# A change to a kernel

A Trainium2 kernel in raw Bass. Each change is traced through the code before it is run; then its result is given, and at the end why.

## The inputs

From the reference program:

~~~python
kernel_name = 'mk_adaln_d1_jaxref_r4_e93ad5'
~~~

The reference program's inputs, by name, type and shape:

~~~text
L0_attn_x: float32 [4, 1024, 256]
L0_attn_W_q: float32 [256, 256]
L0_attn_b_q: float32 [256]
L0_attn_W_k: float32 [256, 256]
L0_attn_b_k: float32 [256]
L0_attn_W_v: float32 [256, 256]
L0_attn_b_v: float32 [256]
L0_attn_W_o: float32 [256, 256]
L0_attn_b_o: float32 [256]
L0_ffn_in_proj_w: float32 [768, 256]
L0_ffn_in_proj_b: float32 [768]
L0_ffn_out_proj_w: float32 [256, 256]
L0_ffn_out_proj_b: float32 [256]
L0_ffn_ln1_g: float32 [256]
L0_ffn_ln1_b: float32 [256]
L0_ffn_ln2_g: float32 [256]
L0_ffn_ln2_b: float32 [256]
L0_ffn_wg: float32 [256, 8]
L0_ffn_w1: float32 [8, 256, 1024]
L0_ffn_b1: float32 [8, 1024]
L0_ffn_w2: float32 [8, 1024, 256]
L0_ffn_b2: float32 [8, 256]
L0_c: float32 [4, 256]
L0_wmod: float32 [256, 1536]
~~~

## The kernel

This version passes the check below. Parts that the changes do not touch are left out, as marked.

~~~python
from contextlib import ExitStack, contextmanager
import concourse.bass as bass
from concourse import mybir
F32 = mybir.dt.float32
BF16 = mybir.dt.bfloat16
I32 = mybir.dt.int32
U32 = mybir.dt.uint32
ALU = mybir.AluOpType
ACT = mybir.ActivationFunctionType
AX = mybir.AxisListType
P = 128
B = 4
T = 1024
D = 256
KC = D // P
NT = T // P
TILES = B * NT
# ... lines 18 to 21 left out
HALF = 512
E = 8
# ... lines 24 to 26 left out
EPS = 1e-5
LOWEST = -3.0e38
# ... lines 29 to 35 left out
    def wait(self, sem, n=1):
        name = sem.name
        self.seen[name] = (sem, self.seen.get(name, (sem, 0))[1] + n)
        self.eng.wait_ge(sem, self.seen[name][1])
    @contextmanager
    def rounds(self, start, end):
        with self.eng.Fori(start, end) as i:
            before = dict(self.seen)
            yield i
            for name, (sem, n) in self.seen.items():
                more = n - before.get(name, (sem, 0))[1]
                if more:
                    self.eng.sem_inc(sem, -more)
            self.seen = {name: (sem, before.get(name, (sem, 0))[1]) for name, (sem, _) in self.seen.items()}
def fold_experts(nc, ins, hold):
    with ExitStack() as ctx:
        sb = lambda name, shape, dt=F32: ctx.enter_context(nc.sbuf_tensor(name, shape, dt))
        sem = lambda name: ctx.enter_context(nc.semaphore(name))
# ... lines 54 to 57 left out
        w12 = [sb(f"f_w12_{n}", [P, KC, D]) for n in range(2)]
        b12 = [sb(f"f_b12_{n}", [1, D]) for n in range(2)]
# ... lines 60 to 62 left out
        w_in = [sem("f_w_in0"), sem("f_w_in1")]
# ... lines 64 to 131 left out
def prepare(nc, ins, hold):
    x, c_t, wmod = ins["x"], ins["c_t"], ins["wmod"]
    with ExitStack() as ctx:
        sb = lambda name, shape, dt=F32: ctx.enter_context(nc.sbuf_tensor(name, shape, dt))
        sem = lambda name: ctx.enter_context(nc.semaphore(name))
# ... lines 137 to 141 left out
        rows = sb("p_rows", [B, 6, D])
# ... lines 143 to 146 left out
        x_in, w_in, c_in, out_done = sem("p_x_in"), sem("p_w_in"), sem("p_c_in"), sem("p_out")
        bn_done, var_ready, std_ready, stat_link = sem("p_bn"), sem("p_var"), sem("p_std"), sem("p_link")
# ... lines 149 to 267 left out
def attention(nc, ins, hold):
    x, scratch, x2_dram = ins["x"], hold["qk_scratch"], hold["x2"]
    mean_rstd1, mean_var2, ca1_sa = hold["mean_rstd1"], hold["mean_rstd2"], hold["ca1_sa"]
    with ExitStack() as ctx:
        sb = lambda name, shape, dt=F32: ctx.enter_context(nc.sbuf_tensor(name, shape, dt))
        ps = lambda name, shape: ctx.enter_context(nc.psum_tensor(name, shape, F32))
        sem = lambda name: ctx.enter_context(nc.semaphore(name))
# ... lines 275 to 277 left out
        ident, tri = sb("ident", [P, P]), sb("tri", [P, HALF])
# ... lines 279 to 282 left out
        stat = sb("stat", [P, NT, 2])
# ... lines 284 to 299 left out
        after = o_sb[:, 0:P]
# ... lines 301 to 307 left out
        w_in, c_in, x_in, ga_in, xg_in = sem("w_in"), sem("c_in"), sem("x_in"), sem("ga_in"), sem("xg_in")
# ... lines 309 to 320 left out
        o_out, x2_ready, x2_out, link, init = sem("o_out"), sem("x2_ready"), sem("x2_out"), sem("link"), sem("init")
# ... lines 322 to 348 left out
        def _(sp):
# ... lines 350 to 389 left out
            def one_round(r):
# ... lines 391 to 428 left out
        def _(pool):
# ... lines 430 to 458 left out
            def one_round(r):
                b = r.b
                pool.wait_ge(ga_in, 16 * b + 16)
                nc.gpsimd.tensor_tensor(gabo[:], ga[:], bo[:], ALU.mult).then_inc(xg_ready, 1)
                pool.wait_ge(xg_ready, 2 * b + (1 + FREE))
                pool.wait_ge(xg_in, 16 * b + 16)
                nc.gpsimd.tensor_tensor(xg[:], xg[:], gabo[:].unsqueeze(1).to_broadcast([P, NT, D]), ALU.add)\
                    .then_inc(xg_ready, 1)
                if r.last:
                    return
                for s in range(SLOTS):
                    times_sine(r, s)
                for s in range(SLOTS):
                    third_part(r, s)
                move_v(r)
# ... lines 474 to 483 left out
        def _(pe):
# ... lines 485 to 488 left out
            def project(r, n):
                bank_empty(pe, r, ("project", n))
                bank = bank_ps[:, r.turns["project", n] % 2, :]
                if n < TRANSPOSES:
                    half, k = divmod(n, KC)
                    pe.wait_ge(ln_done, r.following(NT, 4 * (half + 1) + FREE))
                    for i in range(4):
                        last = nc.tensor.transpose(bank[:, i * P:(i + 1) * P],
                                                   xn[:, 4 * half + i, k * P:(k + 1) * P], ident[:])
                    last.then_inc(bank_for_act, 1)
                elif n < TRANSPOSES + QK_USES:
                    half, s = divmod(n - TRANSPOSES, SLOTS)
                    if s == 0:
                        bank_moved(pe, r, ("project", 2 * half))
                        bank_moved(pe, r, ("project", 2 * half + 1))
                    for k in range(KC):
                        last = nc.tensor.matmul(bank, wqk[:, k, s * P:(s + 1) * P], ht[:, k, half * HALF:(half + 1) * HALF],
                                                start=(k == 0), stop=(k == KC - 1))
                    last.then_inc(bank_for_act, 1)
                else:
                    i = n - TRANSPOSES - QK_USES
                    for t in (2 * i, 2 * i + 1):
                        for k in range(KC):
                            last = nc.tensor.matmul(bank[:, (t % 2) * D:(t % 2 + 1) * D],
                                                    ht[:, k, t * P:(t + 1) * P], wv[:, k, :],
                                                    start=(k == 0), stop=(k == KC - 1))
                    last.then_inc(bank_for_dve, 1)
# ... lines 516 to 581 left out
            def one_round(r):
# ... lines 583 to 627 left out
        def _(act):
# ... lines 629 to 631 left out
            def projected(r, n):
                turn = r.turns["project", n]
                bank, read = bank_ps[:, turn % 2, :], bank_read[turn % 2]
                if n < TRANSPOSES:
                    half, k = divmod(n, KC)
                    c.wait(bank_for_act)
                    nc.scalar.activation(ht[:, k, half * HALF:(half + 1) * HALF], bank, ACT.Identity,
                                         bias=ca1_sa[:, 1, k, bass.ds(r.b + r.ahead, 1)],
                                         scale=ca1_sa[:, 0, k, bass.ds(r.b + r.ahead, 1)]).then_inc(read, 1)
                else:
# ... lines 642 to 645 left out
                    nc.scalar.activation(qk[:, s, half * HALF:(half + 1) * HALF], bank, ACT.Identity,
                                         bias=bqk[:, s:s + 1]).then_inc(read, 1)
# ... lines 648 to 664 left out
            def one_round(r):
# ... lines 666 to 708 left out
        def _(dve):
# ... lines 710 to 715 left out
            def hand_over(*instructions):
                for ins in instructions:
                    ins.then_inc(link, 1)
                c.wait(link, len(instructions))
            def norm(r, half):
                if half == 0:
                    hand_over(nc.vector.tensor_copy(stat[:], mean_rstd1[:, bass.ds(NT * r.b + NT * r.ahead, NT), :]))
                    dve.wait_ge(x_in, r.following(16, 16))
                    dve.wait_ge(x2_out, r.batch(16, SENT))
                for t in range(4 * half, 4 * half + 4):
                    nc.vector.tensor_scalar(xn[:, t, :], xb[:, t, :], stat[:, t, 0:1], stat[:, t, 1:2],
                                            ALU.subtract, ALU.mult).then_inc(ln_done, 1)
# ... lines 728 to 748 left out
            def chunk_maximum(r, slot, ch):
# ... lines 750 to 753 left out
                if diagonal:
                    ins = nc.vector.tensor_tensor_reduce(
                        out=junk[:, turn % 2, 0:keys], in0=bank_ps[:, turn % 2, 0:keys], in1=tri[:, HALF - keys:HALF],
                        scale=1.0, scalar=LOWEST, op0=ALU.add, op1=ALU.max, accum_out=mp[:, row, 0:1])
# ... lines 758 to 795 left out
            def one_round(r):
# ... lines 797 to 861 left out
def batch_attention(nc, ins, hold):
    with ExitStack() as ctx:
        sb = lambda name, shape, dt=F32: ctx.enter_context(nc.sbuf_tensor(name, shape, dt))
        sem = lambda name: ctx.enter_context(nc.semaphore(name))
        ps = lambda name, shape: ctx.enter_context(nc.psum_tensor(name, shape, F32))
        H2 = 4
        D2 = D // H2
        w_in, w_out, bias_in, bias_out = (sb("b_w_in", [P, KC, 3 * D]), sb("b_w_out", [P, KC, D]),
                                          sb("b_bias_in", [P, 3 * D]), sb("b_bias_out", [P, D]))
        cb1, sbb, ident = sb("b_cb1", [P, B, D]), sb("b_sb", [P, B, D]), sb("b_ident", [P, P])
        x2 = [sb(f"b_x2_{n}", [P, B, D]) for n in range(2)]
        h = [sb(f"b_h_{n}", [P, B, D]) for n in range(2)]
        hb = [sb(f"b_hb_{n}", [P, B, D]) for n in range(2)]
        h_t = sb("b_h_t", [P, KC, B * P])
        qkv = [sb(f"b_qkv_{n}", [P, B, 3 * D]) for n in range(2)]
        stat = [sb(f"b_stat_{n}", [P, B, 2]) for n in range(2)]
        prod = [sb(f"b_prod_{n}", [P, B, D]) for n in range(4)]
        score, top, pr, total = sb("b_score", [P, B, B, H2]), sb("b_top", [P, B, H2]), sb("b_pr", [P, B, B, H2]), sb("b_total", [P, B, H2])
        o, o_t = sb("b_o", [P, B, D]), sb("b_o_t", [P, KC, B * P])
        y = sb("b_y", [P, B, D])
        st6, st2 = sb("b_st6", [P, B, 6]), sb("b_st2", [P, B, 2])
        t_ps, qkv_ps, y_ps = ps("b_t_ps", [P, 2, HALF]), ps("b_qkv_ps", [P, 2, 2 * HALF]), ps("b_y_ps", [P, 2, HALF])
        mean_rstd2, mean_rstd3, y_all = hold["mean_rstd2"], hold["mean_rstd3"], hold["y_all"]
# ... lines 885 to 907 stand in the diff
            sp.sem_inc(x2_free, 2)
            for dst, src in ((w_in, "w_in"), (w_out, "w_out")):
                sp.dma_start(dst[:], ins[src].rearrange("(c p) n -> p c n", p=P)).then_inc(c_in, 16)
            for dst, src in ((bias_in, "b_in"), (bias_out, "b_out")):
                sp.dma_start(dst[:], ins[src].partition_broadcast(P)).then_inc(c_in, 16)
            sp.dma_start(ident[:], ins["ident"]).then_inc(c_in, 16)
            for dst, n in ((cb1, 2), (sbb, 3)):
                sp.dma_start(dst[:], hold["mod_rows"][n].partition_broadcast(P)).then_inc(c_in, 16)
            with c.rounds(0, PAIRS) as i:
                for n in range(2):
                    c.wait(x2_free)
                    for b in range(B):
                        sp.dma_start(x2[n][:, b, :], x2v[n][:, bass.ds(i, 1), b, :].rearrange("p o d -> p (o d)"))                          .then_inc(x2_in[n], 16)
        @block.tensor
# ... lines 922 to 928 stand in the diff
                        last = nc.tensor.transpose(t_ps[:, k, b * P:(b + 1) * P], h[n][:, b, k * P:(k + 1) * P], ident[:])
                    last.then_inc(t_full, 1)
                c.wait(t_read, 2)
                for b in range(B):
                    c.wait(qkv_read)
                    for lo, hi in ((0, HALF), (HALF, 3 * D)):
                        for k in range(KC):
# ... lines 936 to 942 stand in the diff
                    for b in range(B):
                        last = nc.tensor.transpose(y_ps[:, k, b * P:(b + 1) * P], o[:, b, k * P:(k + 1) * P], ident[:])
                    last.then_inc(o_full, 1)
                c.wait(o_read, 2)
                for u in range(2):
                    for b in (2 * u, 2 * u + 1):
                        for k in range(KC):
# ... lines 950 to 999 stand in the diff
            def hand_over(*instructions):
                for ins in instructions:
                    ins.then_inc(link, 1)
                c.wait(link, len(instructions))
            dve.sem_inc(y_copied, 1)
            hand_over(nc.vector.tensor_scalar(mean_rstd2[:, :, 1], mean_rstd2[:, :, 1], EPS, None, ALU.add))
            dve.sem_inc(var_ready, 1)
            c.wait(std_ready)
# ... lines 1008 to 1014 stand in the diff
                hand_over(*[nc.vector.scalar_tensor_tensor(h[n][:, b, :], x2[n][:, b, :], stat[n][:, b, 0:1], cb1[:, b, :],
                                                           ALU.subtract, ALU.mult) for b in range(B)])
                dve.sem_inc(x2_free, 1)
                hand_over(*[nc.vector.scalar_tensor_tensor(h[n][:, b, :], h[n][:, b, :], stat[n][:, b, 1:2], sbb[:, b, :],
# ... lines 1019 to 1032 stand in the diff
                                                        AX.X, ALU.add))
                    sums[-1].then_inc(link, 1)
                c.wait(link, B)
                hand_over(nc.vector.tensor_reduce(top[:], score[:].rearrange("p l m h -> p l h m"), AX.X, ALU.max))
# ... lines 1037 to 1042 stand in the diff
                hand_over(nc.vector.tensor_tensor(pr[:], pr[:], total[:].unsqueeze(2).to_broadcast([P, B, B, H2]), ALU.mult))
                dve.sem_inc(pr_for_pool, 1)
# ... lines 1045 to 1057 stand in the diff
                    c.wait(y_full)
# ... lines 1059 to 1071 stand in the diff
        sem = lambda name: ctx.enter_context(nc.semaphore(name))
        ps = lambda name, shape: ctx.enter_context(nc.psum_tensor(name, shape, F32))
        R = 4
        NR = TILES // R
        mean_rstd3, y_all = hold["mean_rstd3"], hold["y_all"]
        slots_in, slots_out = hold["slots_in"], hold["slots_out"]
        g1, b1, g2, b2 = (sb(f"e_{n}", [P, D]) for n in ("g1", "b1", "g2", "b2"))
        gb, gain, shift = sb("e_gb", [P, B, D]), sb("e_gain", [P, B, D]), sb("e_shift", [P, B, D])
        ident, wg = sb("e_ident", [P, P]), sb("e_wg", [P, KC, E])
        w12, b12 = sb("e_w12", [P, E, KC, D]), sb("e_b12", [P, E, D])
        order, upto, ones = sb("e_order", [P, E]), sb("e_upto", [P, P], BF16), sb("e_ones", [P, P], BF16)
        upto32 = sb("e_upto32", [P, P])
        stat = [sb(f"e_stat_{n}", [P, R, 2]) for n in range(2)]
        y1 = [sb(f"e_y1_{n}", [P, R, D]) for n in range(2)]
        y1_t = [sb(f"e_y1_t_{n}", [P, KC, R * P]) for n in range(2)]
        logits, expo = sb("e_logits", [P, TILES, E]), sb("e_expo", [P, TILES, E])
        top, gate, first, kept = sb("e_top", [P, TILES]), sb("e_gate", [P, TILES]), sb("e_first", [P, TILES]), sb("e_kept", [P, TILES])
        hot, hot16 = sb("e_hot", [P, TILES, E]), sb("e_hot16", [P, TILES, E], BF16)
        sums = [sb(f"e_sums_{n}", [P, TILES, E]) for n in range(2)]
        place, slot, to, frm = sb("e_place", [P, TILES]), sb("e_slot", [P, TILES]), sb("e_to", [P, TILES]), sb("e_from", [P, TILES])
        to_i, frm_i = sb("e_to_i", [P, TILES], I32), sb("e_from_i", [P, TILES], I32)
        rows = [sb(f"e_rows_{n}", [P, R, D]) for n in range(2)]
# ... lines 1094 to 1119 stand in the diff
            for dst, src in ((g1, "g1"), (b1, "ln1_b"), (g2, "g2"), (b2, "ln2_b"), (order, "order")):
                sp.dma_start(dst[:], ins[src].partition_broadcast(P)).then_inc(S["c_in"], 16)
            sp.dma_start(ident[:], ins["ident"]).then_inc(S["c_in"], 16)
            sp.dma_start(upto32[:], ins["upto"]).then_inc(S["c_in"], 16)
            sp.dma_start(wg[:], ins["wg"].rearrange("(c p) e -> p c e", p=P)).then_inc(S["c_in"], 16)
            sp.dma_start(gb[:], hold["mod_rows"][1].partition_broadcast(P)).then_inc(S["c_in"], 16)
# ... lines 1126 to 1146 stand in the diff
            pe.wait_ge(S["c_in"], CONSTS)
            with c.rounds(0, NR // 2):
                for n in range(2):
                    c.wait(S["y1_for_pe"])
                    for k in range(KC):
                        for t in range(R):
# ... lines 1153 to 1157 left out
                        for k in range(KC):
                            last = nc.tensor.matmul(p_ps[n][:, t * E:(t + 1) * E], y1_t[n][:, k, t * P:(t + 1) * P], wg[:, k, :],
                                                    start=(k == 0), stop=(k == KC - 1))
                    last.then_inc(S["logit_full"], 1)
            pe.wait_ge(S["init"], 2)
            c.wait(S["hot_ready"])
# ... lines 1164 to 1185 stand in the diff
            c.wait(S["var_ready"])
            nc.scalar.activation(mean_rstd3[:, :, 1], mean_rstd3[:, :, 1], ACT.Sqrt).then_inc(S["std_ready"], 1)
            act.sem_inc(S["logit_read"], 2)
            with c.rounds(0, NR // 2) as i:
                for n in range(2):
                    tiles = bass.ds(2 * R * i + R * n, R)
# ... lines 1192 to 1195 left out
                    nc.scalar.activation(y_all[:, tiles, :], y1[n][:], ACT.Copy).then_inc(S["y_kept"], 1)
                    c.wait(S["logit_full"])
                    nc.scalar.activation(logits[:, tiles, :].rearrange("p t e -> p (t e)"), p_ps[n][:, 0:R * E], ACT.Copy)\
                        .then_inc(S["logits_ready"], 1)
                    c.wait(S["logits_ready"])
                    act.sem_inc(S["logit_read"], 1)
# ... lines 1202 to 1223 stand in the diff
            nc.gpsimd.memset(ones[:], 1.0).then_inc(S["init"], 1)
            pool.wait_ge(S["c_in"], CONSTS)
            pool.wait_ge(S["init"], 1)
            nc.gpsimd.tensor_copy(upto[:], upto32[:]).then_inc(S["init"], 1)
            pool.wait_ge(S["init"], 2)
            nc.gpsimd.tensor_tensor(gain[:], gb[:], g2[:].unsqueeze(1).to_broadcast([P, B, D]), ALU.mult).then_inc(S["init"], 1)
# ... lines 1230 to 1235 stand in the diff
                    out=slots_in, out_offset=bass.IndirectOffsetOnAxis(ap=to_i[:, t:t + 1], axis=0),
                    in_=y_all[:, t, :], in_offset=None, bounds_check=E * CAP - 1, oob_is_err=False)\
# ... lines 1238 to 1252 stand in the diff
            def hand_over(*instructions):
                for ins_ in instructions:
                    ins_.then_inc(S["link"], 1)
                c.wait(S["link"], len(instructions))
            hand_over(nc.vector.tensor_scalar(mean_rstd3[:, :, 1], mean_rstd3[:, :, 1], EPS, None, ALU.add))
            dve.sem_inc(S["var_ready"], 1)
# ... lines 1259 to 1261 left out
            dve.sem_inc(S["y_kept"], 2)
# ... lines 1263 to 1272 left out
                    dve.sem_inc(S["y1_for_pe"], 1)
                    dve.sem_inc(S["y1_for_act"], 1)
# ... lines 1275 to 1279 left out
            dve.sem_inc(S["exp_in"], 1)
# ... lines 1281 to 1304 left out
                      nc.vector.tensor_scalar(frm[:], slot[:], float(E * CAP - 1), None, ALU.min))
            hand_over(nc.vector.tensor_copy(to_i[:], to[:]), nc.vector.tensor_copy(frm_i[:], frm[:]))
            dve.sem_inc(S["to_ready"], 1)
            dve.sem_inc(S["from_ready"], 1)
            c.wait(S["exp_out"])
            hand_over(nc.vector.tensor_reduce(gate[:], expo[:], AX.X, ALU.add))
# ... lines 1311 to 1316 stand in the diff
                for n in range(2):
                    c.wait(res_out[n], 16)
                    for u in range(2):
                        c.wait(S["res_full"])
                        hand_over(nc.vector.tensor_tensor(
                            res[n][:, 2 * u:2 * u + 2, :], p_ps[u][:].rearrange("p (t d) -> p t d", t=2),
                            b12[:, bass.ds(2 * i + n, 1), :].to_broadcast([P, 2, D]), ALU.add))
                        dve.sem_inc(S["res_read"], 1)
                    dve.sem_inc(S["res_ready"], 1)
# ... lines 1326 to 1365 stand in the diff
        dram = lambda name, shape, dt=F32: nc.dram_tensor(name, shape, dt, kind="Internal").ap()
        hold = {
            "mean_rstd1": sb("mean_rstd1", [P, TILES, 2]),
            "mean_rstd2": sb("mean_rstd2", [P, TILES, 2]),
            "ca1_sa": sb("ca1_sa", [P, 2, KC, B]),
# ... lines 1371 to 1383 left out
        hold["y_all"] = sb("y_all", [P, TILES, D])
# ... lines 1385 to 1445 left out
~~~

## The check

Each version is built for the chip and then run in the instruction-level simulator with its race detector on. The run must end, and the outputs must be finite and agree with the reference within bounds. A version can fail by a data race, a semaphore race, a deadlock, NaN or inf, wrong values, a read of memory that it has not written, or a refusal by the build. The simulator fills memory that was never written with NaN and refuses most reads of bytes that still belong to an earlier tile.

## Change 1, to the kernel above

~~~diff
--- before.py
+++ after.py
@@ -885,23 +885,24 @@
         c_in, y_done = sem("b_c_in"), sem("b_y_done")
         x2_in, x2_free = [sem("b_x2_in0"), sem("b_x2_in1")], sem("b_x2_free")
         var_ready, std_ready, h_for_pe, h_for_pool = sem("b_var"), sem("b_std"), sem("b_h_for_pe"), sem("b_h_for_pool")
+        h_free, hb_free, hb_made = sem("b_h_free"), sem("b_hb_free"), sem("b_hb_made")
         hb_ready, t_full, t_read = sem("b_hb_ready"), sem("b_t_full"), sem("b_t_read")
         qkv_full, qkv_out, qkv_read = sem("b_qkv_full"), sem("b_qkv_out"), sem("b_qkv_read")
-        qkv_ready, qkv_for_pool = sem("b_qkv_ready"), sem("b_qkv_for_pool")
+        qkv_for_pool = sem("b_qkv_for_pool")
+        qkv_ready, bias_added, prod_free = sem("b_qkv_ready"), sem("b_bias_added"), sem("b_prod_free")
         qk_product, pr_for_pool, v_product = sem("b_qk_product"), sem("b_pr_for_pool"), sem("b_v_product")
         exp_in, exp_out, o_ready, o_full, o_read = sem("b_exp_in"), sem("b_exp_out"), sem("b_o_ready"), sem("b_o_full"), sem("b_o_read")
         y_full, y_read, y_ready, y_copied, link = sem("b_y_full"), sem("b_y_read"), sem("b_y_ready"), sem("b_y_copied"), sem("b_link")
         block = ctx.enter_context(nc.Block())
         x2v = hold["x2"].rearrange("(b i n p) d -> n p i b d", b=B, n=2, p=P)
-        def schedule(c, front, back):
-            front(0, 0)
+        def schedule(c, one_round):
+            one_round(0, None, None, 1)
+            one_round(1, 0, None, 0)
             with c.rounds(0, PAIRS - 1) as i:
-                for n in range(2):
-                    front(2 * i + (n + 1), 1 - n)
-                    back(2 * i + n, n)
-            front(NT - 1, 1)
-            back(NT - 2, 0)
-            back(NT - 1, 1)
+                for this in (1, 2):
+                    one_round(2 * i + (this + 1), 2 * i + this, 2 * i + (this - 1), this % 2)
+            one_round(None, NT - 1, NT - 2, 1)
+            one_round(None, None, NT - 1, 0)
         @block.sync
         def _(sp):
             c = Counts(sp)
@@ -922,7 +923,7 @@
         def _(pe):
             c = Counts(pe)
             pe.wait_ge(c_in, 16 * 7)
-            def front(tile, n):
+            def project(n):
                 c.wait(h_for_pe)
                 for k in range(KC):
                     for b in range(B):
@@ -936,7 +937,7 @@
                             last = nc.tensor.matmul(qkv_ps[:, b % 2, lo:hi], h_t[:, k, b * P:(b + 1) * P],
                                                     w_in[:, k, lo:hi], start=(k == 0), stop=(k == KC - 1))
                     last.then_inc(qkv_full, 1)
-            def back(tile, n):
+            def output():
                 c.wait(y_read, 2)
                 c.wait(o_ready)
                 for k in range(KC):
@@ -950,50 +951,75 @@
                             last = nc.tensor.matmul(y_ps[:, u, (b % 2) * D:(b % 2 + 1) * D], o_t[:, k, b * P:(b + 1) * P],
                                                     w_out[:, k, :], start=(k == 0), stop=(k == KC - 1))
                     last.then_inc(y_full, 1)
-            schedule(c, front, back)
+            def one_round(after, this, before, n):
+                if after is not None:
+                    project(1 - n)
+                if this is not None:
+                    output()
+            schedule(c, one_round)
         @block.scalar
         def _(act):
             c = Counts(act)
             c.wait(var_ready)
             nc.scalar.activation(mean_rstd2[:, :, 1], mean_rstd2[:, :, 1], ACT.Sqrt).then_inc(std_ready, 1)
             act.sem_inc(qkv_read, 2)
-            def front(tile, n):
-                for k in range(KC):
-                    c.wait(t_full)
-                    nc.scalar.activation(h_t[:, k, :], t_ps[:, k, :], ACT.Copy).then_inc(t_read, 1)
-                for b in range(B):
-                    c.wait(qkv_full)
-                    nc.scalar.activation(qkv[n][:, b, :], qkv_ps[:, b % 2, 0:3 * D], ACT.Copy).then_inc(qkv_out, 1)
-            def back(tile, n):
-                c.wait(exp_in)
-                nc.scalar.activation(pr[:], score[:], ACT.Exp, scale=D2 ** -0.5).then_inc(exp_out, 1)
-                for k in range(KC):
-                    c.wait(o_full)
-                    nc.scalar.activation(o_t[:, k, :], y_ps[:, k, :], ACT.Copy).then_inc(o_read, 1)
-                c.wait(y_ready)
-                nc.scalar.activation(y_all[:].rearrange("p (b t) d -> p b t d", b=B)[:, :, bass.ds(tile, 1), :]
-                                     .rearrange("p b o d -> p b (o d)"), y[:], ACT.Copy).then_inc(y_copied, 1)
-            schedule(c, front, back)
+            def one_round(after, this, before, n):
+                if after is not None:
+                    for k in range(KC):
+                        c.wait(t_full)
+                        nc.scalar.activation(h_t[:, k, :], t_ps[:, k, :], ACT.Copy).then_inc(t_read, 1)
+                if this is not None:
+                    c.wait(exp_in)
+                    nc.scalar.activation(pr[:], score[:], ACT.Exp, scale=D2 ** -0.5).then_inc(exp_out, 1)
+                if before is not None:
+                    c.wait(y_ready)
+                    nc.scalar.activation(y_all[:].rearrange("p (b t) d -> p b t d", b=B)[:, :, bass.ds(before, 1), :]
+                                         .rearrange("p b o d -> p b (o d)"), y[:], ACT.Copy).then_inc(y_copied, 1)
+                if after is not None:
+                    for b in range(B):
+                        c.wait(qkv_full)
+                        nc.scalar.activation(qkv[1 - n][:, b, :], qkv_ps[:, b % 2, 0:3 * D], ACT.Copy).then_inc(qkv_out, 1)
+                        c.wait(qkv_out)
+                        act.sem_inc(qkv_read, 1)
+                        act.sem_inc(qkv_for_pool, 1)
+                if this is not None:
+                    for k in range(KC):
+                        c.wait(o_full)
+                        nc.scalar.activation(o_t[:, k, :], y_ps[:, k, :], ACT.Copy).then_inc(o_read, 1)
+            schedule(c, one_round)
         @block.gpsimd
         def _(pool):
             c = Counts(pool)
             pool.wait_ge(c_in, 16 * 7)
-            def front(tile, n):
-                c.wait(h_for_pool)
-                nc.gpsimd.tensor_tensor(hb[n][:], h[n][:], bias_out[:].unsqueeze(1).to_broadcast([P, B, D]), ALU.add)                    .then_inc(hb_ready, 1)
-                for b in range(B):
-                    c.wait(qkv_out)
-                    nc.gpsimd.tensor_tensor(qkv[n][:, b, :], qkv[n][:, b, :], bias_in[:], ALU.add).then_inc(qkv_ready, 1)
-                    pool.sem_inc(qkv_read, 1)
-            def back(tile, n):
-                c.wait(qkv_for_pool)
-                nc.gpsimd.tensor_tensor(prod[3][:], qkv[n][:, 3:4, 0:D].to_broadcast([P, B, D]), qkv[n][:, :, D:2 * D],
-                                        ALU.mult).then_inc(qk_product, 1)
-                c.wait(pr_for_pool)
-                nc.gpsimd.tensor_tensor(prod[3][:].rearrange("p m (h d) -> p m h d", h=H2),
-                                        qkv[n][:, :, 2 * D:3 * D].rearrange("p m (h d) -> p m h d", h=H2),
-                                        pr[:, 3, :, :].unsqueeze(3).to_broadcast([P, B, H2, D2]), ALU.mult)                    .then_inc(v_product, 1)
-            schedule(c, front, back)
+            def one_round(after, this, before, n):
+                if this is not None:
+                    c.wait(prod_free, 2)
+                    for l in (2, 3):
+                        nc.gpsimd.tensor_tensor(prod[l][:], qkv[n][:, l:l + 1, 0:D].to_broadcast([P, B, D]),
+                                                qkv[n][:, :, D:2 * D], ALU.mult).then_inc(qk_product, 1)
+                if after is not None:
+                    c.wait(h_for_pool)
+                    c.wait(hb_free)
+                    nc.gpsimd.tensor_tensor(hb[1 - n][:], h[1 - n][:], bias_out[:].unsqueeze(1).to_broadcast([P, B, D]), ALU.add)\
+                        .then_inc(hb_made, 1)
+                    c.wait(hb_made)
+                    pool.sem_inc(h_free, 1)
+                    pool.sem_inc(hb_ready, 1)
+                if this is not None:
+                    c.wait(pr_for_pool)
+                    for l in (2, 3):
+                        nc.gpsimd.tensor_tensor(prod[l][:].rearrange("p m (h d) -> p m h d", h=H2),
+                                                qkv[n][:, :, 2 * D:3 * D].rearrange("p m (h d) -> p m h d", h=H2),
+                                                pr[:, l, :, :].unsqueeze(3).to_broadcast([P, B, H2, D2]), ALU.mult)\
+                            .then_inc(v_product, 1)
+                if after is not None:
+                    for b in range(B):
+                        c.wait(qkv_for_pool)
+                        nc.gpsimd.tensor_tensor(qkv[1 - n][:, b, :], qkv[1 - n][:, b, :], bias_in[:], ALU.add)\
+                            .then_inc(bias_added, 1)
+                    c.wait(bias_added, B)
+                    pool.sem_inc(qkv_ready, 1)
+            schedule(c, one_round)
         @block.vector
         def _(dve):
             c = Counts(dve)
@@ -1008,7 +1034,11 @@
             hand_over(nc.vector.reciprocal(mean_rstd2[:, :, 1], mean_rstd2[:, :, 1]))
             dve.wait_ge(c_in, 16 * 7)
             dve.sem_inc(y_read, 2)
-            def front(tile, n):
+            dve.sem_inc(h_free, 2)
+            dve.sem_inc(hb_free, 2)
+            dve.sem_inc(prod_free, 2)
+            def norm(tile, n):
+                c.wait(h_free)
                 hand_over(nc.vector.tensor_copy(stat[n][:], mean_rstd2[:].rearrange("p (b t) s -> p b t s", b=B)
                                                 [:, :, bass.ds(tile, 1), :].rearrange("p b o s -> p b (o s)")))
                 c.wait(x2_in[n], 64)
@@ -1019,14 +1049,13 @@
                                                            ALU.mult, ALU.add) for b in range(B)])
                 dve.sem_inc(h_for_pe, 1)
                 dve.sem_inc(h_for_pool, 1)
-            def back(tile, n):
-                c.wait(qkv_ready, B)
-                dve.sem_inc(qkv_for_pool, 1)
+            def attend(n):
+                c.wait(qkv_ready)
                 hand_over(*[nc.vector.tensor_tensor(prod[l][:], qkv[n][:, l:l + 1, 0:D].to_broadcast([P, B, D]),
-                                                    qkv[n][:, :, D:2 * D], ALU.mult) for l in range(3)])
+                                                    qkv[n][:, :, D:2 * D], ALU.mult) for l in range(2)])
                 sums = []
                 for l in range(B):
-                    if l == 3:
+                    if l >= 2:
                         c.wait(qk_product)
                     sums.append(nc.vector.tensor_reduce(score[:, l, :, :].rearrange("p m h -> p (m h)"),
                                                         prod[l][:].rearrange("p m (h d) -> p (m h) d", h=H2),
@@ -1037,6 +1066,7 @@
                 hand_over(nc.vector.tensor_tensor(score[:], score[:], top[:].unsqueeze(2).to_broadcast([P, B, B, H2]),
                                                   ALU.subtract))
                 dve.sem_inc(exp_in, 1)
+            def weigh(n):
                 c.wait(exp_out)
                 hand_over(nc.vector.tensor_reduce(total[:], pr[:].rearrange("p l m h -> p l h m"), AX.X, ALU.add))
                 hand_over(nc.vector.reciprocal(total[:], total[:]))
@@ -1045,13 +1075,16 @@
                 hand_over(*[nc.vector.tensor_tensor(prod[l][:].rearrange("p m (h d) -> p m h d", h=H2),
                                                     qkv[n][:, :, 2 * D:3 * D].rearrange("p m (h d) -> p m h d", h=H2),
                                                     pr[:, l, :, :].unsqueeze(3).to_broadcast([P, B, H2, D2]), ALU.mult)
-                            for l in range(3)])
-                c.wait(v_product)
-                hand_over(*[nc.vector.tensor_tensor(prod[l][:, 0:2, :], prod[l][:, 0:2, :], prod[l][:, 2:4, :], ALU.add)
-                            for l in range(B)])
+                            for l in range(2)])
+                pairs = lambda l: nc.vector.tensor_tensor(prod[l][:, 0:2, :], prod[l][:, 0:2, :], prod[l][:, 2:4, :], ALU.add)
+                hand_over(pairs(0), pairs(1))
+                c.wait(v_product, 2)
+                hand_over(pairs(2), pairs(3))
                 hand_over(*[nc.vector.tensor_tensor(o[:, l, :], prod[l][:, 0, :], prod[l][:, 1, :], ALU.add)
                             for l in range(B)])
                 dve.sem_inc(o_ready, 1)
+                dve.sem_inc(prod_free, 2)
+            def output(tile, n):
                 c.wait(y_copied)
                 c.wait(hb_ready)
                 for u in range(2):
@@ -1059,13 +1092,23 @@
                     nc.vector.tensor_tensor(y[:, 2 * u:2 * u + 2, :], y_ps[:, u, :].rearrange("p (b d) -> p b d", b=2),
                                             hb[n][:, 2 * u:2 * u + 2, :], ALU.add).then_inc(y_done, 1)
                 c.wait(y_done, 2)
+                dve.sem_inc(hb_free, 1)
                 dve.sem_inc(y_read, 2)
                 dve.sem_inc(y_ready, 1)
                 hand_over(*[nc.vector.bn_stats(st6[:, b, :], y[:, b, :]) for b in range(B)])
                 hand_over(*[nc.vector.bn_aggr(st2[:, b, :], st6[:, b, :]) for b in range(B)])
                 hand_over(nc.vector.tensor_copy(mean_rstd3[:].rearrange("p (b t) s -> p b t s", b=B)
                                                 [:, :, bass.ds(tile, 1), :].rearrange("p b o s -> p b (o s)"), st2[:]))
-            schedule(c, front, back)
+            def one_round(after, this, before, n):
+                if after is not None:
+                    norm(after, 1 - n)
+                if this is not None:
+                    attend(n)
+                if before is not None:
+                    output(before, 1 - n)
+                if this is not None:
+                    weigh(n)
+            schedule(c, one_round)
 def experts(nc, ins, hold):
     with ExitStack() as ctx:
         sb = lambda name, shape, dt=F32: ctx.enter_context(nc.sbuf_tensor(name, shape, dt))
@@ -1094,26 +1137,27 @@
         rows_t = [sb(f"e_rows_t_{n}", [P, KC, R * P]) for n in range(2)]
         res = [sb(f"e_res_{n}", [P, R, D]) for n in range(2)]
         got = sb("e_got", [P, TILES, D])
-        st6, mr4 = sb("e_st6", [P, R, 6]), sb("e_mr4", [P, TILES, 2])
-        x2 = [sb(f"e_x2_{n}", [P, R, D]) for n in range(2)]
-        fin = [sb(f"e_fin_{n}", [P, R, D]) for n in range(2)]
+        st6, mr4 = sb("e_st6", [P, R, 6]), [sb(f"e_mr4_{n}", [P, R, 2]) for n in range(2)]
+        minus = [sb(f"e_minus_{n}", [P, R]) for n in range(2)]
+        x2 = sb("e_x2", [P, TILES, D])
+        z, zn = [sb(f"e_z_{n}", [P, R, D]) for n in range(2)], [sb(f"e_zn_{n}", [P, R, D]) for n in range(2)]
         t_ps = [ps(f"e_t_ps{n}", [P, KC, HALF]) for n in range(2)]
         p_ps = [ps(f"e_p_ps{n}", [P, HALF]) for n in range(2)]
         q_ps = [ps(f"e_q_ps{n}", [P, HALF]) for n in range(2)]
-        names = ("c_in", "w_in", "link", "var_ready", "std_ready", "y1_for_pe", "y1_for_act", "y1_free", "t_full", "t_read",
+        names = ("c_in", "link", "var_ready", "std_ready", "y1_for_pe", "y1_for_act", "y1_free", "t_full", "t_read",
                  "logit_full", "logit_read", "logits_ready", "exp_in", "exp_out", "hot_ready", "count_ready", "to_ready",
                  "from_ready", "scattered", "rows_free", "rows_t_ready", "res_full", "res_read", "res_ready",
-                 "all_out", "gain_ready", "z_ready", "xb_ready", "x2_free", "fin_ready", "init", "y_kept", "all_y")
+                 "all_out", "x2_in", "xb_ready", "z_ready", "z_normal", "zn_free", "scaled", "fin_ready", "fin_for_sp",
+                 "init", "y_kept", "all_y", "w_in", "rstd_ready")
         S = {n: sem("e_" + n) for n in names}
         rows_in, res_out = [sem("e_rows_in0"), sem("e_rows_in1")], [sem("e_res_out0"), sem("e_res_out1")]
-        x2_in, fin_out = [sem("e_x2_in0"), sem("e_x2_in1")], [sem("e_fin_out0"), sem("e_fin_out1")]
+        fin_out = sem("e_fin_out")
         gathered = sem("e_gathered")
         block = ctx.enter_context(nc.Block())
-        CONSTS = 16 * 12
+        CONSTS, WEIGHTS = 16 * 9, 16 * 3
         slots_v = slots_in.rearrange("(i n t p) d -> n p i t d", n=2, t=R, p=P)
         res_v = slots_out.rearrange("(i n t p) d -> n p i t d", n=2, t=R, p=P)
-        x2_v = hold["x2"].rearrange("(b n t p) d -> n p b t d", n=2, t=R, p=P)
-        out_v = hold["out"].rearrange("(b n t p) d -> n p b t d", n=2, t=R, p=P)
+        out_v = hold["out"].rearrange("(t p) d -> p t d", p=P)
         @block.sync
         def _(sp):
             c = Counts(sp)
@@ -1126,21 +1170,20 @@
             for h in range(2):
                 e = E // 2
                 sp.dma_start(w12[:, h * e:(h + 1) * e, :, :], hold["w12"].rearrange("(e c p) n -> p e c n", c=KC, p=P)
-                             [:, h * e:(h + 1) * e, :, :]).then_inc(S["c_in"], 16)
-            sp.dma_start(b12[:], hold["b12"].partition_broadcast(P)).then_inc(S["c_in"], 16)
+                             [:, h * e:(h + 1) * e, :, :]).then_inc(S["w_in"], 16)
+            sp.dma_start(b12[:], hold["b12"].partition_broadcast(P)).then_inc(S["w_in"], 16)
+            sp.dma_start(x2[:], hold["x2"].rearrange("(t p) d -> p t d", p=P)).then_inc(S["x2_in"], 16)
             sp.sem_inc(S["rows_free"], 2)
-            sp.sem_inc(S["x2_free"], 2)
             sp.wait_ge(S["scattered"], 16 * TILES)
             with c.rounds(0, E // 2) as i:
                 for n in range(2):
                     c.wait(S["rows_free"])
                     sp.dma_start(rows[n][:], slots_v[n][:, bass.ds(i, 1), :, :].rearrange("p o t d -> p (o t) d"))\
                       .then_inc(rows_in[n], 16)
-            with c.rounds(0, B) as b:
-                for n in range(2):
-                    c.wait(S["x2_free"])
-                    sp.dma_start(x2[n][:], x2_v[n][:, bass.ds(b, 1), :, :].rearrange("p o t d -> p (o t) d"))\
-                      .then_inc(x2_in[n], 16)
+            for r in range(NR):
+                c.wait(S["fin_for_sp"])
+                sp.dma_start(out_v[:, R * r:R * (r + 1), :], x2[:, R * r:R * (r + 1), :]).then_inc(fin_out, 16)
+            sp.wait_ge(fin_out, 16 * NR)
         @block.tensor
         def _(pe):
             c = Counts(pe)
@@ -1164,22 +1207,31 @@
             flat = hot16[:].rearrange("p t e -> p (t e)")
             nc.tensor.matmul(q_ps[0][:, 0:TILES * E], upto[:], flat, start=True, stop=True)
             nc.tensor.matmul(q_ps[1][:, 0:TILES * E], ones[:], flat, start=True, stop=True).then_inc(S["count_ready"], 1)
-            with c.rounds(0, E // 2) as i:
+            def transpose_rows(n):
+                c.wait(rows_in[n], 16)
+                for k in range(KC):
+                    for t in range(R):
+                        last = nc.tensor.transpose(t_ps[n][:, k, t * P:(t + 1) * P], rows[n][:, t, k * P:(k + 1) * P], ident[:])
+                    last.then_inc(S["t_full"], 1)
+            def multiply(expert, n):
+                c.wait(S["t_read"], KC)
+                for u in range(2):
+                    c.wait(S["res_read"])
+                    for t in (2 * u, 2 * u + 1):
+                        for k in range(KC):
+                            last = nc.tensor.matmul(p_ps[u][:, (t % 2) * D:(t % 2 + 1) * D], rows_t[n][:, k, t * P:(t + 1) * P],
+                                                    w12[:, bass.ds(expert, 1), k, :].rearrange("p o n -> p (o n)"),
+                                                    start=(k == 0), stop=(k == KC - 1))
+                    last.then_inc(S["res_full"], 1)
+            pe.wait_ge(S["w_in"], WEIGHTS)
+            transpose_rows(0)
+            with c.rounds(0, E // 2 - 1) as i:
                 for n in range(2):
-                    c.wait(rows_in[n], 16)
-                    for k in range(KC):
-                        for t in range(R):
-                            last = nc.tensor.transpose(t_ps[n][:, k, t * P:(t + 1) * P], rows[n][:, t, k * P:(k + 1) * P], ident[:])
-                        last.then_inc(S["t_full"], 1)
-                    c.wait(S["t_read"], KC)
-                    c.wait(S["res_read"], 2)
-                    for u in range(2):
-                        for t in (2 * u, 2 * u + 1):
-                            for k in range(KC):
-                                last = nc.tensor.matmul(p_ps[u][:, (t % 2) * D:(t % 2 + 1) * D], rows_t[n][:, k, t * P:(t + 1) * P],
-                                                        w12[:, bass.ds(2 * i + n, 1), k, :].rearrange("p o n -> p (o n)"),
-                                                        start=(k == 0), stop=(k == KC - 1))
-                        last.then_inc(S["res_full"], 1)
+                    transpose_rows(1 - n)
+                    multiply(2 * i + n, n)
+            transpose_rows(1)
+            multiply(E - 2, 0)
+            multiply(E - 1, 1)
         @block.scalar
         def _(act):
             c = Counts(act)
@@ -1202,22 +1254,36 @@
             act.sem_inc(S["all_y"], 1)
             c.wait(S["exp_in"])
             nc.scalar.activation(expo[:], expo[:], ACT.Exp).then_inc(S["exp_out"], 1)
-            with c.rounds(0, E // 2) as i:
+            def rows_from_ps(n):
+                for k in range(KC):
+                    c.wait(S["t_full"])
+                    nc.scalar.activation(rows_t[n][:, k, :], t_ps[n][:, k, :], ACT.Copy).then_inc(S["t_read"], 1)
+                act.sem_inc(S["rows_free"], 1)
+            def store(pair, n):
+                c.wait(S["res_ready"])
+                act.dma_start(res_v[n][:, bass.ds(pair, 1), :, :].rearrange("p o t d -> p (o t) d"), res[n][:])\
+                   .then_inc(res_out[n], 16)
+            rows_from_ps(0)
+            with c.rounds(0, E // 2 - 1) as i:
                 for n in range(2):
-                    for k in range(KC):
-                        c.wait(S["t_full"])
-                        nc.scalar.activation(rows_t[n][:, k, :], t_ps[n][:, k, :], ACT.Copy).then_inc(S["t_read"], 1)
-                    act.sem_inc(S["rows_free"], 1)
-                    c.wait(S["res_ready"])
-                    act.dma_start(res_v[n][:, bass.ds(i, 1), :, :].rearrange("p o t d -> p (o t) d"), res[n][:])\
-                       .then_inc(res_out[n], 16)
-            c.wait(S["var_ready"])
-            nc.scalar.activation(mr4[:, :, 1], mr4[:, :, 1], ACT.Sqrt).then_inc(S["std_ready"], 1)
-            with c.rounds(0, B) as b:
+                    rows_from_ps(1 - n)
+                    store(i, n)
+            rows_from_ps(1)
+            store(E // 2 - 1, 0)
+            store(E // 2 - 1, 1)
+            def deviation(n):
+                c.wait(S["var_ready"])
+                nc.scalar.activation(mr4[n][:, :, 1], mr4[n][:, :, 1], ACT.Sqrt).then_inc(S["std_ready"], 1)
+            def normalise(n):
+                c.wait(S["rstd_ready"])
+                c.wait(S["zn_free"])
+                for t in range(R):
+                    last = nc.scalar.activation(zn[n][:, t, :], z[n][:, t, :], ACT.Identity,
+                                                bias=minus[n][:, t:t + 1], scale=mr4[n][:, t, 1:2]).then_inc(S["z_normal"], 1)
+            with c.rounds(0, NR // 2):
                 for n in range(2):
-                    c.wait(S["fin_ready"])
-                    act.dma_start(out_v[n][:, bass.ds(b, 1), :, :].rearrange("p o t d -> p (o t) d"), fin[n][:])\
-                       .then_inc(fin_out[n], 16)
+                    deviation(n)
+                    normalise(n)
         @block.gpsimd
         def _(pool):
             c = Counts(pool)
@@ -1230,6 +1296,11 @@
             pool.wait_ge(S["init"], 3)
             nc.gpsimd.tensor_tensor(shift[:], gb[:], b2[:].unsqueeze(1).to_broadcast([P, B, D]), ALU.mult).then_inc(S["init"], 1)
             pool.wait_ge(S["init"], 4)
+            pool.wait_ge(S["x2_in"], 16)
+            for b in range(B):
+                nc.gpsimd.tensor_tensor(x2[:, NT * b:NT * (b + 1), :], x2[:, NT * b:NT * (b + 1), :],
+                                        shift[:, b:b + 1, :].to_broadcast([P, NT, D]), ALU.add).then_inc(S["xb_ready"], 1)
+            c.wait(S["xb_ready"], B)
             c.wait(S["to_ready"])
             for t in range(TILES):
                 nc.gpsimd.indirect_dma_start(
@@ -1238,15 +1309,23 @@
                     .then_inc(S["scattered"], 16)
             c.wait(S["from_ready"])
             c.wait(S["all_out"])
-            for t in range(TILES):
-                nc.gpsimd.indirect_dma_start(
-                    out=got[:, t, :], out_offset=None, in_=slots_out,
-                    in_offset=bass.IndirectOffsetOnAxis(ap=frm_i[:, t:t + 1], axis=0)).then_inc(gathered, 16)
-            with c.rounds(0, B) as b:
-                for n in range(2):
-                    c.wait(x2_in[n], 16)
-                    nc.gpsimd.tensor_tensor(x2[n][:], x2[n][:], shift[:, bass.ds(b, 1), :].to_broadcast([P, R, D]), ALU.add)\
-                        .then_inc(S["xb_ready"], 1)
+            def gather(r):
+                for t in range(R * r, R * (r + 1)):
+                    nc.gpsimd.indirect_dma_start(
+                        out=got[:, t, :], out_offset=None, in_=slots_out,
+                        in_offset=bass.IndirectOffsetOnAxis(ap=frm_i[:, t:t + 1], axis=0)).then_inc(gathered, 16)
+            for r in range(NR + 3):
+                if r < NR:
+                    gather(r)
+                if r >= 3:
+                    n = (r - 3) % 2
+                    c.wait(S["scaled"])
+                    rows = x2[:, R * (r - 3):R * (r - 2), :]
+                    nc.gpsimd.tensor_tensor(rows, rows, zn[n][:], ALU.add)\
+                        .then_inc(S["fin_ready"], 1)
+                    c.wait(S["fin_ready"])
+                    pool.sem_inc(S["zn_free"], 1)
+                    pool.sem_inc(S["fin_for_sp"], 1)
         @block.vector
         def _(dve):
             c = Counts(dve)
@@ -1311,6 +1390,7 @@
             hand_over(nc.vector.reciprocal(gate[:], gate[:]))
             hand_over(nc.vector.tensor_tensor(gate[:], gate[:], kept[:], ALU.mult))
             dve.sem_inc(S["res_read"], 2)
+            dve.wait_ge(S["w_in"], WEIGHTS)
             for n in range(2):
                 dve.sem_inc(res_out[n], 16)
             with c.rounds(0, E // 2) as i:
@@ -1326,40 +1406,38 @@
             for n in range(2):
                 c.wait(res_out[n], 16)
             dve.sem_inc(S["all_out"], 1)
-            dve.wait_ge(gathered, 16 * TILES)
-            with c.rounds(0, NR) as r:
-                tiles = bass.ds(R * r, R)
-                hand_over(nc.vector.tensor_copy(stat[0][:, :, 0], gate[:, tiles]))
+            dve.wait_ge(S["init"], 4)
+            dve.sem_inc(S["zn_free"], 2)
+            def total(r, n):
+                hand_over(nc.vector.tensor_copy(stat[n][:, :, 0], gate[:, bass.ds(R * r, R)]))
+                dve.wait_ge(gathered, 16 * R * r + 16 * R)
                 hand_over(*[nc.vector.scalar_tensor_tensor(
-                    y1[0][:, t, :], got[:, bass.ds(R * r + t, 1), :].rearrange("p o d -> p (o d)"), stat[0][:, t, 0:1],
+                    z[n][:, t, :], got[:, bass.ds(R * r + t, 1), :].rearrange("p o d -> p (o d)"), stat[n][:, t, 0:1],
                     y_all[:, bass.ds(R * r + t, 1), :].rearrange("p o d -> p (o d)"), ALU.mult, ALU.add) for t in range(R)])
-                hand_over(nc.vector.tensor_copy(y_all[:, tiles, :], y1[0][:]),
-                          *[nc.vector.bn_stats(st6[:, t, :], y1[0][:, t, :]) for t in range(R)])
-                hand_over(*[nc.vector.bn_aggr(stat[1][:, t, :], st6[:, t, :]) for t in range(R)])
-                hand_over(nc.vector.tensor_copy(mr4[:, tiles, :], stat[1][:]))
-            hand_over(nc.vector.tensor_scalar(mr4[:, :, 1], mr4[:, :, 1], EPS, None, ALU.add))
-            dve.sem_inc(S["var_ready"], 1)
-            c.wait(S["std_ready"])
-            hand_over(nc.vector.reciprocal(mr4[:, :, 1], mr4[:, :, 1]))
-            for n in range(2):
-                dve.sem_inc(fin_out[n], 16)
-            dve.wait_ge(S["init"], 4)
-            with c.rounds(0, B) as b:
+                hand_over(*[nc.vector.bn_stats(st6[:, t, :], z[n][:, t, :]) for t in range(R)])
+                hand_over(*[nc.vector.bn_aggr(mr4[n][:, t, :], st6[:, t, :]) for t in range(R)])
+                hand_over(nc.vector.tensor_scalar(mr4[n][:, :, 1], mr4[n][:, :, 1], EPS, None, ALU.add))
+                dve.sem_inc(S["var_ready"], 1)
+            def invert(n):
+                c.wait(S["std_ready"])
+                hand_over(nc.vector.reciprocal(mr4[n][:, :, 1], mr4[n][:, :, 1]))
+                hand_over(nc.vector.scalar_tensor_tensor(minus[n][:], mr4[n][:, :, 0], -1.0, mr4[n][:, :, 1], ALU.mult, ALU.mult))
+                dve.sem_inc(S["rstd_ready"], 1)
+            def scale(b, n):
+                c.wait(S["z_normal"], R)
+                hand_over(nc.vector.tensor_tensor(zn[n][:], zn[n][:], gain[:, bass.ds(b, 1), :].to_broadcast([P, R, D]), ALU.mult))
+                dve.sem_inc(S["scaled"], 1)
+            total(0, 0)
+            invert(0)
+            with c.rounds(0, NR // 2 - 1) as i:
                 for n in range(2):
-                    tile = NT * b + R * n
-                    c.wait(fin_out[n], 16)
-                    hand_over(nc.vector.tensor_copy(stat[n][:], mr4[:, bass.ds(tile, R), :]))
-                    gain_b = gain[:, bass.ds(b, 1), :].rearrange("p o d -> p (o d)")
-                    hand_over(*[nc.vector.scalar_tensor_tensor(
-                        y1[n][:, t, :], y_all[:, bass.ds(tile + t, 1), :].rearrange("p o d -> p (o d)"), stat[n][:, t, 0:1], gain_b,
-                        ALU.subtract, ALU.mult) for t in range(R)])
-                    c.wait(S["xb_ready"])
-                    hand_over(*[nc.vector.scalar_tensor_tensor(fin[n][:, t, :], y1[n][:, t, :], stat[n][:, t, 1:2], x2[n][:, t, :],
-                                                               ALU.mult, ALU.add) for t in range(R)])
-                    dve.sem_inc(S["x2_free"], 1)
-                    dve.sem_inc(S["fin_ready"], 1)
-            for n in range(2):
-                c.wait(fin_out[n], 16)
+                    total(2 * i + (n + 1), 1 - n)
+                    scale(i, n)
+                    invert(1 - n)
+            total(NR - 1, 1)
+            scale(B - 1, 0)
+            invert(1)
+            scale(B - 1, 1)
 def build(nc, ins, outs, stop=None):
     with ExitStack() as ctx:
         sb = lambda name, shape, dt=F32: ctx.enter_context(nc.sbuf_tensor(name, shape, dt))
~~~

### Trace

1. Hunks in order.
   - Batch attention, declarations and `schedule`: new `h_free`, `hb_free`, `hb_made`, `bias_added`, `prod_free`; `schedule` takes three tiles per round.
   - PE: `project`, `output`.
   - Activation: the `qkv` copy gives `qkv_read` and `qkv_for_pool`; the copy of `y` moves.
   - Pool: takes `prod[2]` and `prod[3]`, `hb`, and the bias.
   - Vector: `norm`, `attend`, `weigh`, `output`.
   - Experts, declarations: `mr4`, `minus`, `z`, `zn` doubled; `x2` whole; `CONSTS` 9, `WEIGHTS` 3.
   - SP: one `x2` load, stores per `r`.
   - PE and Activation: expert loop skewed by one; `deviation`, `normalise`.
   - Pool: shift added to `x2`, gathers in groups of R, final add.
   - Vector: `total`, `invert`, `scale`; partial waits on `gathered`.

2. Schedule, with NT = 8 and taking PAIRS as 4. The rounds are (0,-,-,1), (1,0,-,0), then for i=0 (2,1,0,1), (3,2,1,0), for i=2 (6,5,4,1), (7,6,5,0), and finally (-,7,6,1), (-,-,7,0). Each tile is projected, attended and output once. Buffer `1 - n` is 0 for even `after` and 1 for odd, and matches `before`.

3. Can `norm(2, 0)` overwrite `h[0]` while PE or Pool reads it? `c.wait(h_free)` asks for 3: 2 initial plus Pool's increment for tile 0, given after `c.wait(hb_made)`. For PE, `attend(0)` already waited `qkv_ready`, which follows `bias_added`, `qkv_for_pool`, `qkv_out` and `qkv_full` of tile 0. Both readers are finished.

4. Can Activation write `qkv[0]` for tile 2 under readers of tile 0? It first waits `exp_in` of tile 1, given by Vector after `weigh(0)`. That call handed over its own reads and passed `c.wait(v_product, 2)`, which covers Pool. `qkv_ps` banks: PE waits `qkv_read`, given by Activation only after `c.wait(qkv_out)`. Closed.

5. `prod[2]`, `prod[3]`: Pool waits `prod_free` 2, then 4, where the second needs `weigh(0)` finished with `pairs(2)`, `pairs(3)` and the sums. Vector reads `prod[2]` for scores at `qk_product` 1 and `prod[3]` at 2; Pool's second write waits `pr_for_pool`, which Vector gives after those reads. Pool reads `qkv[n]` after its own `c.wait(bias_added, B)` in the preceding round, so the cross-core warning of the Trainium skill's GPSIMD Engine Reference is met.

6. Does round (2,1,0,1) lock up? Pool's `hb_free` needs 3, so `output(0, 0)` on Vector. That call needs `y_copied` 1 (given at start), `hb_ready` 1, and `y_full` from PE's `output()` in the preceding round, which uses `o_ready` of `weigh(0)` and `o_read` of Activation's preceding round. None needs the blocked Pool. `weigh(1)` later needs `v_product`, after Pool is released. PE's `output()` for tile 1 needs `y_read` 4, given by `output(0, 0)` before `weigh(1)`. The last round needs only tile 7's `y_full`, already queued. No cycle.

7. Experts, space in bytes per partition. Tensors up to `frm_i` make 65952; `rows`, `rows_t`, `res` 24576 give 90528; `got` 32768 gives 123296; `st6`, `mr4`, `minus` 192 give 123488; `x2` 32768 and `z`, `zn` 16384 give 172640. `y_all` 32768 and the visible statistics (three of 256 bytes each if `mean_rstd3` is like the others, `ca1_sa` 64) reach 206240. The usable figure is about 208 KiB. Some held tensors are left out, so the total cannot be closed, but nothing printed exceeds the limit.

8. Constants: five broadcasts, `ident`, `upto32`, `wg`, `gb` are 9; two halves of `w12` and `b12` are 3. PE and Vector both wait `WEIGHTS` before use.

9. Expert loop on PE: T(0); i=0: T(1), M(0), T(0), M(1); i=2: T(1), M(4), T(0), M(5); then T(1), M(6), M(7). Reuse of `t_ps[0]` follows M(0)'s `t_read` 2. Activation rewrites `rows_t[0]` only after `t_full` of a transpose queued behind M(0), and the TensorE page states matmuls complete in program order. `res_read` is 2 initially and +1 per bank read; Vector's additions alternate the banks likewise. `store` gives `res_out[n]` and Vector waits both before `all_out`.

10. Final pipeline: total(0,0), invert(0); i=0: total(1,1), scale(0,0), invert(1), total(2,0), scale(0,1), invert(0); the end is total(7,1), scale(3,0), invert(1), scale(3,1). Batch is r//2, right for 8 tiles a batch. `z[0]`, `mr4[0]` and `minus[0]` are rewritten at total(2,0), after scale(0,0) waited `z_normal` R. `zn[0]` needs `zn_free` 3, given by Pool after the add of r=0. Pool performs that add after issuing gather(3), while Vector needs only gathers 0 and 1 by then: no deadlock. `x2` rows are stored after `fin_for_sp`, following `c.wait(S["fin_ready"])`. `minus` is -mean*rstd, so Identity gives (z-mean)*rstd.

11. What orders the gathered rows? Every DMA of `gather(r)` does `.then_inc(gathered, 16)`. Pool issues r=0, 1, 2 and 3, sixteen DMAs, before its first `c.wait(S["scaled"])`; nothing waits between them. Vector waits `dve.wait_ge(gathered, 16 * R * r + 16 * R)`: 64 at r=0, then reads `got[:, 0, :]` to `got[:, 3, :]`. Up to 256 may arrive from the sixteen DMAs.

12. Does one issuing queue make 64 mean the first four? The DMA page of the Trainium skill says a DMA's engines finish independently, and that a shared semaphore can fill with increments of a later DMA before an earlier one has landed. Engines ahead on tiles 4 to 7 can supply part of the 64 while one engine still owes tile 0 its part. At r=1 the threshold is 128 with groups 2 and 3 in flight; the same holds. Only r=7's 512 is the full count. The removed `dve.wait_ge(gathered, 16 * TILES)` was a full count, so it was unambiguous.

13. Does another wait cover it? Vector's steps before `total(0, 0)` are `all_out` and `init` waits, which precede the gathers. The per-slot waits `rows_in[n]`, `x2_in[n]` and `res_out[n]` have one slot's transfers outstanding each; `fin_out`, `scattered` and `w_in` are waited at their totals. Of these, only `gathered` has a partial threshold with later transfers in flight.

14. Weighing. Schedule, buffers, loops and arithmetic hold as printed. The one fault is the threshold on `gathered`, satisfiable by different DMAs' increments, first met at r=0. Its consequence would be an unordered read of `got`, but the ambiguous wait comes first. The forecast is a semaphore race; the remaining doubt is whether the detector takes completions of one Pool queue as ordered.

Verdict before the run: it fails with a semaphore race (chance of passing: 32 in 100).

### Result

The version failed with a semaphore race.

~~~text
SemaphoreRace: DVE (I-7954) waits for semaphore $251 e_gathered >= 64, which can be met by Pool (I-7574) (incremented it to 16), Pool (I-7577) (incremented it to 32), Pool (I-7580) (incremented it to 48), Pool (I-7583) (incremented it to 64) and also by Pool (I-7610) (incremented it to 208), Pool (I-7613) (incremented it to 224), Pool (I-7616) (incremented it to 240), Pool (I-7619) (incremented it to 256): on hardware the wait may pass after either.
~~~

## Trying a fix

Steps 11 and 12 found this fault: the wait at 64 on `e_gathered` may pass on group 0's increments to 16-64 or on group 3's, to 208-256. Each group's increments must follow the previous group's; a Pool wait does that, without another semaphore beside $251.

~~~diff
--- before.py
+++ after.py
@@ -1311,4 +1311,6 @@
             c.wait(S["all_out"])
             def gather(r):
+                if r:
+                    pool.wait_ge(gathered, 16 * R * r)
                 for t in range(R * r, R * (r + 1)):
                     nc.gpsimd.indirect_dma_start(
~~~

Pool now issues group r only after all 16 * R * r earlier increments, so each later increment is ordered after those that Vector's threshold counts. Pool waits there only for DMAs it has already issued, so no cycle arises; `gathered` is never decremented in printed lines. The calls and totals are unchanged, and neither space nor a semaphore is added. The remaining risk is a second fault hidden behind this one in the reordered tail or its arithmetic. Chance of passing: 85 in 100.

The patched version passed the check.

The patch cures the fault in the simulator; it was not run on a chip. Each gather group now starts only after the one before has landed, so the overlap between groups is given up, while Vector's work per group stays. "Each group's increments must follow the previous group's" is too strong: following Vector's wait would also do, and separate semaphores per group need no such order.

## Why change 1 failed

A wait for at least a count is sound when every increment it leaves out is ordered after the wait or after the increments it counts. The DMA page of the Trainium skill gives the ground: engines finish independently, and stale data was observed on trn2 where transfers in flight shared a semaphore. A chip could therefore read stale `got`. Before the change, the one wait for all gathers left no increment out.

The trace in hindsight. The forecast was right, and by the real cause: steps 11 and 12 found it, and step 13 cleared the other waits. Three details are false. In step 10, `total(2, 0)` rewrites `z[0]` and `mr4[0]`, but `minus[0]` is rewritten in the `invert(0)` that follows; that is still after `scale(0, 0)`, so the conclusion stands. In step 6, "needs only tile 7's `y_full`" leaves out `c.wait(y_copied)` and `c.wait(hb_ready)` in `output`; the passing run of the patched version shows no deadlock there. In step 13, `all_out` is an increment that Vector gives and Pool waits for, and nothing makes Vector's later `init` wait precede the gathers; neither counts a gather, so the conclusion stands. The result settles the doubt in step 14: one Pool queue is not enough for the detector to take completions as ordered. Step 2 took PAIRS as 4 from a left-out line, and step 7 guessed the size of `mean_rstd3` and left the sum open; neither bears on the result.

To carry over. When one wait for all DMAs on a semaphore is split into partial thresholds, count the DMAs that may be in flight at each wait. If any beyond the threshold can be, either hold the later DMAs until the counted ones have landed or the wait has passed, or give each outstanding group its own semaphore.
